# A change to a kernel

A Trainium2 kernel in raw Bass. Each change is traced through the code before it is run; then its result is given, and at the end why.

## The inputs

The reference program's inputs, by name, type and shape:

~~~text
x: float32 [64, 64, 1024]
itok_B_78_3631: int32 [64]
itok_B_0_7: int32 [64]
itok_B_2182_4065: int32 [64]
_lenS: int32 [64]
L0_cond_log_dt: float32 [64]
L0_cond_C: float32 [64, 64, 2]
L0_cond_log_A_real: float32 [64, 64]
L0_cond_A_imag: float32 [64, 64]
L0_cond_D: float32 [64]
L1_cond_W_sess: float32 [8, 64, 128]
L1_cond_b_sess: float32 [8, 128]
L1_cond_W2: float32 [128, 64]
L1_cond_b2: float32 [64]
~~~

## The kernel

This version passes the check below.

~~~python
import math
from contextlib import ExitStack
import concourse.bass as bass
from concourse import mybir
F32 = mybir.dt.float32
F32R = mybir.dt.float32r
I32 = mybir.dt.int32
F16 = mybir.dt.float16
ALU = mybir.AluOpType
ACT = mybir.ActivationFunctionType
B, C, T = 64, 64, 1024
N = 64
HID, SESS = 128, 8
P = 128
HALF = T // 2
CH = T // P
DUOS = CH // 2
SPLIT = CH - 3
RAD = 32
KPAD = T + P
QUAD = 4
ROUNDS = C // QUAD
AHEAD = 2
GROUP = 8
BODIES = C // GROUP
PAIRS = C // 2
PG = GROUP // 2
STEPS = 2 * PAIRS
LEAD = 3
EARLY = C - 16
ZRING = 4
MAGIC = 1.5 * 2.0 ** 23
TURN = 6.283185
INV_TURN = 1.0 / (2.0 * math.pi)
LN2_HI = 0.693359375
LN2_LO = math.log(2.0) - LN2_HI
def need(eng, sem, value):
    if isinstance(value, int) and value <= 0:
        return
    eng.wait_ge(sem, value)
def build_program(nc, x, len1, sid, len2, chans, log_dt, cc, log_a, a_imag, dskip, w_sess, b_sess, w2, b2, out):
    kr = nc.dram_tensor("kr", (C, KPAD), F32, kind="Internal").ap()
    xcd = nc.dram_tensor("xcd", (B, C, T), F32, kind="Internal").ap()
    xc_rows = xcd.rearrange("b c t -> (b c) t")
    out_rows = out.rearrange("b c t -> (b c) t")
    toeplitz = bass.AP(kr.tensor, 0, [[KPAD, C], [1, P], [1, T]])
    def chunk_rows(rows, q, h, g):
        view = bass.AP(rows.tensor, 0, [[2 * T, PAIRS], [T, 2], [P, 2], [C * T, B], [2 * P, DUOS], [1, P]])
        return view[bass.ds(q, 1), h, g ^ h].rearrange("q b m t -> (q b) m t")
    ctx = ExitStack()
    with ctx:
        def sb(name, shape, dt=F32):
            return ctx.enter_context(nc.sbuf_tensor(name, shape, dt))
        def sem(name):
            return ctx.enter_context(nc.semaphore(name))
        ident = sb("ident", [P, P])
        row_t = sb("row_t", [P, T], F16)
        len1_i = sb("len1_i", [P, 1], I32)
        duo_t = sb("duo_t", [P, DUOS, P], F16)
        limit = sb("limit", [P, 2])
        sids = sb("sids", [1, B], I32)
        cols = sb("cols", [P, PAIRS, 4])
        w2_s = sb("w2_s", [HID, C])
        b2_col = sb("b2_col", [P, 1])
        ones = sb("ones", [P, P])
        duo_i = sb("duo_i", [P, DUOS, P], I32)
        chan_i = sb("chan_i", [P, 1], I32)
        chan_of = sb("chan_of", [P, 1])
        ints = sb("ints", [P, 3, B], I32)
        ints_f = sb("ints_f", [P, 3, B])
        sess_i = sb("sess_i", [SESS, 1], I32)
        sess_of = sb("sess_of", [SESS, 1])
        onehot = sb("onehot", [SESS, B])
        bs = sb("bs", [SESS, HID])
        la = sb("la", [C, N])
        ai = sb("ai", [C, N])
        ccs = sb("ccs", [C, N, 2])
        ld = sb("ld", [C, 1])
        power = sb("power", [C, 1], I32)
        tiny = sb("tiny", [C, 4])
        dt_c = sb("dt_c", [C, 1])
        small = sb("small", [C, 18, N])
        stack = sb("stack", [C, 4, P])
        zrow = sb("zrow", [C, P])
        exps_i = sb("exps_i", [P, 2, RAD], I32)
        exps = sb("exps", [P, 2, RAD])
        par = sb("par", [P, 4, C])
        phase = sb("phase", [P, 4])
        mag = sb("mag", [P, 2, C, RAD])
        turns = sb("turns", [P, 2, QUAD, RAD])
        nearest = sb("nearest", [P, 3, QUAD, RAD])
        wave = sb("wave", [P, 3, QUAD, RAD])
        e1 = sb("e1", [P, QUAD, RAD])
        e2 = sb("e2", [P, QUAD, RAD])
        dplace = sb("dplace", [P, ROUNDS, RAD])
        krow = sb("krow", [P, RAD])
        xin = sb("xin", [P, PG, 2, DUOS, P])
        wf = sb("wf", [P, GROUP, T])
        wh = sb("wh", [P, 4, T], F32R)
        wl = sb("wl", [P, 4, T], F32R)
        xh = sb("xh", [P, 2, 2, CH * B], F32R)
        xl = sb("xl", [P, 2, 2, CH * B], F32R)
        xf = sb("xf", [P, 2, 2, CH * B])
        yst = sb("yst", [P, 2, 2, DUOS, P])
        xc = sb("xc", [P, PG, T])
        hid = sb("hid", [P, 2, 2, HALF])
        tmask = sb("tmask", [P, 2, HALF], F16)
        z = sb("z", [P, ZRING, T])
        wb = sb("wb", [P, PAIRS, HID])
        row_i = xc[:, PG - 1, :].bitcast(I32)
        ps_t = ctx.enter_context(nc.psum_tensor("ps_t", [P, 2, 512], F32))
        ps_y = ctx.enter_context(nc.psum_tensor("ps_y", [P, 4, 512], F32))
        ps_k = ctx.enter_context(nc.psum_tensor("ps_k", [P, 2, 512], F32))
        ps_o = ps_t
        ps_row = ps_k
        ps_h = ps_y[:].rearrange("p (s b) t -> p s b t", b=2)
        in_ld = sem("in_ld")
        in_la = sem("in_la")
        in_ai = sem("in_ai")
        in_len1 = sem("in_len1")
        in_ints = sem("in_ints")
        in_sids = sem("in_sids")
        in_late = sem("in_late")
        in_d = sem("in_d")
        ident_done = sem("ident_done")
        iota_done = sem("iota_done")
        exps_done = sem("exps_done")
        d_zero = sem("d_zero")
        chain = sem("chain")
        abs_done = sem("abs_done")
        red_half = sem("red_half")
        sin_half = sem("sin_half")
        stack_done = sem("stack_done")
        par_t = sem("par_t")
        par_done = sem("par_done")
        mag_arg = [sem(f"mag_arg{n}") for n in range(2)]
        mag_done = sem("mag_done")
        maker = sem("maker")
        wave_arg = sem("wave_arg")
        wave_done = sem("wave_done")
        sum_done = sem("sum_done")
        e_done = sem("e_done")
        k_done = sem("k_done")
        krow_done = sem("krow_done")
        k_pad = sem("k_pad")
        k_stored = sem("k_stored")
        onehot_done = sem("onehot_done")
        bias_mm = sem("bias_mm")
        limit_done = sem("limit_done")
        tables_done = sem("tables_done")
        x_loaded = [sem(f"x_loaded{n}") for n in range(PG)]
        w_loaded = [sem(f"w_loaded{n}") for n in range(PG)]
        w_first = sem("w_first")
        early_rows = sem("early_rows")
        late_first = sem("late_first")
        late_rest = sem("late_rest")
        xt_done = sem("xt_done")
        xh_done = sem("xh_done")
        xl_done = sem("xl_done")
        wh_done = sem("wh_done")
        wl_done = sem("wl_done")
        conv_done = sem("conv_done")
        y_done = sem("y_done")
        x_added = sem("x_added")
        last_added = sem("last_added")
        y_last = sem("y_last")
        y_stored = [sem(f"y_stored{n}") for n in range(2)]
        xc_loaded = [sem(f"xc_loaded{n}") for n in range(PG)]
        wb_loaded = sem("wb_loaded")
        wb_masked = sem("wb_masked")
        row_done = sem("row_done")
        mm1_done = sem("mm1_done")
        hid_done = sem("hid_done")
        mm2_done = sem("mm2_done")
        tmask_done = sem("tmask_done")
        z_done = sem("z_done")
        out_done = sem("out_done")
        last_out = sem("last_out")
        stored = [sem(f"stored{n}") for n in range(ZRING)]
        block = ctx.enter_context(nc.Block())
        def bodies_of(eng, body):
            body(0)
            with eng.Fori(1, BODIES - 1) as i:
                body(i)
            body(BODIES - 1)
        def makes(i):
            return not isinstance(i, int) or i < BODIES - 1
        def pair_exists(i, k):
            return not isinstance(i, int) or PG * i + k < PAIRS
        MAKER = 5
        def angles(eng, own_engine, j):
            TT, TS = own_engine.tensor_tensor, own_engine.tensor_scalar
            own = par[:, 0, bass.ds(j * QUAD, QUAD)]
            need(eng, e_done, j * 1)
            TT(turns[:], own.unsqueeze(1).unsqueeze(3).to_broadcast([P, 2, QUAD, RAD]),
               exps[:].unsqueeze(2).to_broadcast([P, 2, QUAD, RAD]), ALU.mult).then_inc(maker, 1)
            eng.wait_ge(maker, j * MAKER + 1)
            TS(nearest[:, 0:2], turns[:], phase[:, 0:1], MAGIC, ALU.add, ALU.add).then_inc(maker, 1)
            TS(nearest[:, 2], turns[:, 1], phase[:, 1:2], MAGIC, ALU.add, ALU.add).then_inc(maker, 1)
        first_channels, other_channels = slice(0, AHEAD * QUAD), slice(AHEAD * QUAD, C)
        def decay_arguments(own_engine, n):
            own = (first_channels, other_channels)[n]
            count = own.stop - own.start
            own_engine.tensor_tensor(
                mag[:, :, own, :], par[:, 1, own].unsqueeze(1).unsqueeze(3).to_broadcast([P, 2, count, RAD]),
                exps[:].unsqueeze(2).to_broadcast([P, 2, count, RAD]), ALU.mult).then_inc(mag_arg[n], 1)
        @block.sync
        def _(sp):
            sp.dma_start(ld[:], log_dt.rearrange("(h a) -> h a", a=1)).then_inc(in_ld, 16)
            sp.dma_start(la[:], log_a).then_inc(in_la, 16)
            def load_w(i, k):
                if k % 2 == 0:
                    sp.wait_ge(k_stored, i * 32 + (16 * (k // 2) + 16))
                src = toeplitz[bass.ds(i * GROUP + 2 * k, 2)].rearrange("h s c -> s h c")
                sp.dma_start(wf[:, 2 * (k % PG):2 * (k % PG) + 2, :], src).then_inc(w_loaded[k % PG], 16)
            def store_kernels(j):
                sp.wait_ge(krow_done, j + 1)
                sp.dma_start(kr[bass.ds(j * QUAD, QUAD), 0:T].rearrange("h (a b) -> h a b", b=RAD),
                             krow[:]).then_inc(k_stored, 16)
            def store_channel(i, k, h):
                last = isinstance(i, int) and i == BODIES - 1 and k == PG - 1
                if last and h == 1:
                    sp.wait_ge(last_added, 1)
                else:
                    sp.wait_ge(x_added, i * GROUP + (2 * k + h + 1))
                for g in range(2):
                    sp.dma_start(chunk_rows(xcd, i * PG + k, h, g), yst[g * B:(g + 1) * B, k % 2, h]
                                 ).then_inc(y_last if last else y_stored[k % 2], 16)
            def store_y(i, k):
                for h in range(2):
                    store_channel(i, k, h)
            def load_weights(i, k):
                for b in range(2):
                    s = sp.value_load(sids[0:1, bass.ds(i * GROUP + (2 * k + b), 1)], min_val=0, max_val=SESS - 1)
                    sp.dma_start(wb[b * C:(b + 1) * C, bass.ds(i * PG + k, 1), :].rearrange("c q n -> c (q n)"),
                                 w_sess[bass.ds(s, 1)].rearrange("s c n -> (s c) n")).then_inc(wb_loaded, 16)
            xc_pairs = xc_rows.rearrange("(q b c) t -> b c q t", b=2, c=C)
            def load_rows(b, channels, pairs, done):
                sp.dma_start(xc[b * C + channels.start:b * C + channels.stop, pairs, :], xc_pairs[b, channels, pairs, :]
                             ).then_inc(done, 16)
            def load_first_x(k):
                for h in range(2):
                    for g in range(2):
                        sp.dma_start(xin[g * B:(g + 1) * B, k, h], chunk_rows(x, k, h, g)).then_inc(x_loaded[k], 16)
            load_first_x(0)
            sp.wait_ge(d_zero, 1)
            for q in range(QUAD):
                sp.dma_start(dplace[RAD * (q + 1) - 1:RAD * (q + 1), :, RAD - 1:RAD],
                             bass.AP(dskip.tensor, q, [[C, 1], [QUAD, ROUNDS], [1, 1]]),
                             allow_slow_non_contiguous=True).then_inc(in_d, 16)
            sp.dma_start(kr[:, T:KPAD], zrow[:]).then_inc(k_pad, 16)
            sp.dma_start(len1_i[:], bass.AP(len1.tensor, 0, [[0, 2], [1, B], [1, 1]])).then_inc(in_len1, 16)
            load_first_x(1)
            sp.wait_ge(k_pad, 16)
            store_kernels(0)
            sp.wait_ge(k_stored, 16)
            sp.dma_start(wf[:, 0, :], toeplitz[0]).then_inc(w_first, 16)
            sp.dma_start(wf[:, 1, :], toeplitz[1]).then_inc(w_loaded[0], 16)
            load_w(0, 1)
            store_kernels(1)
            load_first_x(2)
            for n, v in enumerate((len2, chans, sid)):
                sp.dma_start(ints[:, n, :], bass.AP(v.tensor, 0, [[0, P], [1, B]])).then_inc(in_ints, 16)
            sp.dma_start(sids[:], sid.rearrange("(a b) -> a b", a=1)).then_inc(in_sids, 16)
            sp.dma_start(bs[:], b_sess).then_inc(in_late, 16)
            sp.dma_start(w2_s[:], w2).then_inc(in_late, 16)
            sp.dma_start(b2_col[:], bass.AP(b2.tensor, 0, [[0, 2], [1, C], [1, 1]])).then_inc(in_late, 16)
            def body1(i):
                for k in range(PG):
                    if pair_exists(i, k + 2):
                        load_w(i, k + 2)
                    if not (isinstance(i, int) and (i == 0 and k == 0 or i == BODIES - 1 and k == PG - 1)):
                        store_y(i - (k == 0), (k - 1) % PG)
                    if k % 2 == 1 and makes(i):
                        store_kernels(i * 2 + (k // 2 + AHEAD))
                    if isinstance(i, int) and i == 0 and k == 0:
                        sp.wait_ge(in_sids, 16)
                    elif k == 0:
                        sp.wait_ge(wb_loaded, i * (GROUP * 16))
                    load_weights(i, k)
                    if isinstance(i, int) and i == BODIES - 1 and k == 1:
                        sp.wait_ge(tables_done, 1)
                        for n in range(2):
                            sp.wait_ge(y_stored[n], 64 * (EARLY // 4))
                        for b in range(2):
                            load_rows(b, slice(0, EARLY), slice(0, PG), early_rows)
            bodies_of(sp, body1)
            store_y(BODIES - 1, PG - 2)
            store_y(BODIES - 1, PG - 1)
            sp.wait_ge(y_stored[0], 64 * (PAIRS // 2))
            sp.wait_ge(y_stored[1], 64 * (PAIRS // 2 - 1))
            sp.wait_ge(y_last, 64)
            for b in range(2):
                load_rows(b, slice(EARLY, C), slice(0, 1), late_first)
            for b in range(2):
                load_rows(b, slice(EARLY, C), slice(1, PG), late_rest)
            def load_pair(q):
                need(sp, out_done, 2 * (q - PG) + 2)
                sp.dma_start(xc[:, q % PG, :], xc_rows[q * P:(q + 1) * P, :]).then_inc(xc_loaded[q % PG], 16)
            def store_pair(q):
                sp.wait_ge(out_done, 2 * q + 2)
                sp.dma_start(out_rows[q * P:(q + 1) * P, :], z[:, q % ZRING, :]).then_inc(stored[q % ZRING], 16)
            for q in range(PAIRS):
                if q + PG < PAIRS:
                    load_pair(q + PG)
                if q + 1 < PAIRS:
                    store_pair(q)
            for n in range(2):
                sp.wait_ge(out_done if n == 0 else last_out, STEPS - 1 if n == 0 else 1)
                half = slice(n * HALF, (n + 1) * HALF)
                sp.dma_start(out_rows[(PAIRS - 1) * P:PAIRS * P, half], z[:, (PAIRS - 1) % ZRING, half]
                             ).then_inc(stored[(PAIRS - 1) % ZRING], 16)
            for n in range(ZRING):
                sp.wait_ge(stored[n], 16 * (PAIRS // ZRING + (n == (PAIRS - 1) % ZRING)))
        @block.gpsimd
        def _(pool):
            nc.gpsimd.memset(dplace[:], 0.0)
            nc.gpsimd.memset(zrow[:], 0.0).then_inc(d_zero, 1)
            nc.gpsimd.memset(ones[:], 1.0).then_inc(ident_done, 1)
            pool.wait_ge(ident_done, 1)
            nc.gpsimd.affine_select(out=ident[:], in_=ones[:], compare_op=ALU.is_equal, fill=0.0, base=0,
                                    pattern=[[-1, P]], channel_multiplier=1).then_inc(ident_done, 1)
            nc.gpsimd.iota(exps_i[:, 0, :], pattern=[[-1, RAD]], base=RAD - 1, channel_multiplier=0).then_inc(iota_done, 1)
            nc.gpsimd.iota(exps_i[:, 1, :], pattern=[[-RAD, RAD]], base=RAD * (RAD - 1),
                           channel_multiplier=0).then_inc(iota_done, 1)
            nc.gpsimd.iota(duo_i[:], pattern=[[2 * P, DUOS], [1, P]], base=0, channel_multiplier=0).then_inc(iota_done, 1)
            nc.gpsimd.iota(row_i, pattern=[[1, T]], base=0, channel_multiplier=0).then_inc(iota_done, 1)
            for n in range(2):
                pool.wait_ge(iota_done, 4 + n)
                nc.gpsimd.iota(chan_i[n * C:(n + 1) * C, :], pattern=[[0, 1]], base=0,
                               channel_multiplier=1).then_inc(iota_done, 1)
            pool.wait_ge(iota_done, 6)
            nc.gpsimd.iota(sess_i[:], pattern=[[0, 1]], base=0, channel_multiplier=1).then_inc(iota_done, 1)
            pool.wait_ge(iota_done, 2)
            nc.gpsimd.tensor_copy(exps[:], exps_i[:]).then_inc(exps_done, 1)
            pool.wait_ge(exps_done, 1)
            pool.wait_ge(par_done, 1)
            pool.wait_ge(chain, 1)
            angles(pool, nc.gpsimd, 0)
            decay_arguments(nc.gpsimd, 1)
            pool.wait_ge(mag_arg[1], 1)
            def mask_weights(i):
                own = bass.ds(i * PG, PG)
                pool.wait_ge(wb_loaded, i * (GROUP * 16) + GROUP * 16)
                nc.gpsimd.tensor_tensor(wb[:, own, :], wb[:, own, :],
                                        cols[:, own, 2:3].to_broadcast([P, PG, HID]), ALU.mult
                                        ).then_inc(wb_masked, 1)
            def body1(i):
                if not (isinstance(i, int) and i == 0):
                    pool.wait_ge(tables_done, 1)
                    mask_weights(i - 1)
                for k in range(GROUP):
                    if isinstance(i, int) and i == BODIES - 1 and k == GROUP - 1:
                        break
                    pool.wait_ge(y_done, i * GROUP + (k + 1))
                    own = yst[:, (k // 2) % 2, k % 2]
                    nc.gpsimd.tensor_tensor(own, own, xin[:, k // 2, k % 2], ALU.add
                                            ).then_inc(x_added, 1)
            bodies_of(pool, body1)
            mask_weights(BODIES - 1)
            for k in range(STEPS - 1):
                pool.wait_ge(z_done, k + 1)
                m, half = k // 2, slice((k % 2) * HALF, (k % 2 + 1) * HALF)
                nc.gpsimd.tensor_tensor(z[:, m % ZRING, half], z[:, m % ZRING, half], xc[:, m % PG, half], ALU.add
                                        ).then_inc(out_done, 1)
        @block.scalar
        def _(act):
            def load_x(i, k):
                need(act, x_added, i * GROUP + 2 * (k - PG + 1))
                for h in range(2):
                    for g in range(2):
                        act.dma_start(xin[g * B:(g + 1) * B, k % PG, h], chunk_rows(x, i * PG + k, h, g)
                                     ).then_inc(x_loaded[k % PG], 16)
            act.dma_start(ai[:], a_imag).then_inc(in_ai, 16)
            act.dma_start(ccs[:], cc).then_inc(in_ai, 16)
            act.wait_ge(in_la, 16)
            nc.scalar.activation(small[:, 0, :], la[:], ACT.Exp).then_inc(abs_done, 1)
            act.wait_ge(red_half, 1)
            nc.scalar.activation(small[:, 5, :], small[:, 1, :], ACT.Tanh, scale=0.5).then_inc(sin_half, 1)
            nc.scalar.activation(small[:, 6:8, :], small[:, 3:5, :], ACT.Sin, scale=TURN).then_inc(sin_half, 1)
            def waves(j):
                act.wait_ge(wave_arg, j * 2 + 1)
                nc.scalar.activation(wave[:, 0:2], wave[:, 0:2], ACT.Sin, scale=-TURN, bias=phase[:, 2:3]
                                     ).then_inc(wave_done, 1)
                act.wait_ge(wave_arg, j * 2 + 2)
                nc.scalar.activation(wave[:, 2], wave[:, 2], ACT.Sin, scale=-TURN, bias=phase[:, 3:4]
                                     ).then_inc(wave_done, 1)
            def decays(n):
                own = (first_channels, other_channels)[n]
                act.wait_ge(mag_arg[n], 1)
                nc.scalar.activation(mag[:, :, own, :], mag[:, :, own, :], ACT.Exp).then_inc(mag_done, 1)
            def split_x(i, k):
                act.wait_ge(xt_done, i * PG + (k + 1))
                need(act, conv_done, i * GROUP + (2 * k - 2))
                nc.scalar.copy(xf[:, k % 2], ps_t[:])
                nc.scalar.copy(xh[:, k % 2], ps_t[:]).then_inc(xh_done, 1)
            act.wait_ge(par_t, 1)
            nc.scalar.copy(par[:, 0:2], ps_k[:, 1, 0:2 * C].rearrange("p (q h) -> p q h", q=2)).then_inc(par_done, 1)
            decays(0)
            waves(0)
            split_x(0, 0)
            waves(1)
            def split_w(i, k):
                if isinstance(i, int) and i == 0 and k == 0:
                    act.wait_ge(w_first, 16)
                else:
                    act.wait_ge(w_loaded[(k // 2) % PG], i * 16 + (16 * (k // GROUP) + 16))
                need(act, conv_done, i * GROUP + (k // 2 * 2 - 2))
                nc.scalar.copy(wh[:, k % 4, P:], wf[:, k % GROUP, P:]).then_inc(wh_done, 1)
            for h in range(2):
                split_w(0, h)
            decays(1)
            def body1(i):
                for k in range(PG):
                    if pair_exists(i, k + 2) and not (isinstance(i, int) and i == 0 and k == 0):
                        load_x(i, k + 2)
                    if pair_exists(i, k + 1):
                        split_x(i, k + 1)
                        split_w(i, 2 * (k + 1))
                        if k % 2 == 0 and makes(i):
                            waves(i * 2 + (k // 2 + AHEAD))
                        split_w(i, 2 * (k + 1) + 1)
            bodies_of(act, body1)
            act.wait_ge(k_done, ROUNDS)
            act.wait_ge(krow_done, ROUNDS)
            act.wait_ge(tables_done, 1)
            nc.scalar.copy(ps_row[:], row_t[:].rearrange("p (n t) -> p n t", n=2)).then_inc(row_done, 1)
            for k in range(STEPS):
                act.wait_ge(mm1_done, k + 1)
                need(act, mm2_done, k - 1)
                for b in range(2):
                    nc.scalar.activation(hid[:, k % 2, b, :], ps_h[:, k % 2, b, :], ACT.Gelu,
                                         bias=cols[:, k // 2, b:b + 1]).then_inc(hid_done, 1)
        @block.vector
        def _(dve):
            steps = [0]
            def link(ins):
                steps[0] += 1
                ins.then_inc(chain, 1)
                dve.wait_ge(chain, steps[0])
            for n, v in enumerate((0.25, 0.0)):
                part = slice(n * N, (n + 1) * N)
                nc.vector.memset(phase[part, 0:1], v)
                nc.vector.memset(phase[part, 1:2], v + 0.25)
                nc.vector.memset(phase[part, 2:3], v * TURN)
                last = nc.vector.memset(phase[part, 3:4], (v + 0.25) * TURN)
            link(last)
            s = [small[:, n, :] for n in range(18)]
            c_re, c_im = ccs[:, :, 0], ccs[:, :, 1]
            TT, TS, STT = nc.vector.tensor_tensor, nc.vector.tensor_scalar, nc.vector.scalar_tensor_tensor
            def reduce(j):
                dve.wait_ge(maker, j * MAKER + 2)
                STT(wave[:, 0:2], nearest[:, 0:2], MAGIC, turns[:], ALU.subtract, ALU.subtract).then_inc(wave_arg, 1)
                dve.wait_ge(maker, j * MAKER + 3)
                STT(wave[:, 2], nearest[:, 2], MAGIC, turns[:, 1], ALU.subtract, ALU.subtract).then_inc(wave_arg, 1)
            whole, rem, poly = tiny[:, 0:1], tiny[:, 1:2], tiny[:, 2:3]
            dve.wait_ge(in_ld, 16)
            link(TS(whole, ld[:], 1.0 / math.log(2.0), MAGIC, ALU.mult, ALU.add))
            link(TS(whole, whole, -MAGIC, -126.0, ALU.add, ALU.max))
            link(STT(rem, whole, -LN2_HI, ld[:], ALU.mult, ALU.add))
            link(STT(rem, whole, -LN2_LO, rem, ALU.mult, ALU.add))
            TS(power[:], whole, 127.0, 2.0 ** 23, ALU.add, ALU.mult)
            link(TS(poly, rem, 1.0 / math.factorial(7), None, ALU.mult))
            for n in range(6, 0, -1):
                link(STT(poly, poly, 1.0 / math.factorial(n), rem, ALU.add, ALU.mult))
            link(STT(dt_c[:], poly, 1.0, power[:].bitcast(F32), ALU.add, ALU.mult))
            dve.wait_ge(in_ai, 32)
            dve.wait_ge(abs_done, 1)
            TS(s[1], s[0], dt_c[:], -1.0, ALU.mult, ALU.mult)
            link(TS(s[2], ai[:], dt_c[:], INV_TURN, ALU.mult, ALU.mult))
            TS(s[8], s[2], 0.5, MAGIC, ALU.mult, ALU.add)
            link(TS(s[10], s[2], 0.5, 0.25, ALU.mult, ALU.add))
            TS(s[9], s[10], MAGIC, -MAGIC, ALU.add, ALU.add)
            link(TS(s[8], s[8], -MAGIC, None, ALU.add))
            STT(s[3], s[2], 0.5, s[8], ALU.mult, ALU.subtract)
            TT(s[4], s[10], s[9], ALU.subtract).then_inc(red_half, 1)
            for n in range(2):
                part = slice(n * N, (n + 1) * N)
                nc.vector.tensor_copy(stack[:, 0, part], s[2])
                nc.vector.tensor_copy(stack[:, 1, part], s[1]).then_inc(stack_done, 1)
            TT(s[11], s[0], s[0], ALU.mult)
            TT(s[12], ai[:], ai[:], ALU.mult)
            TT(s[13], c_re, s[0], ALU.mult)
            TT(s[14], c_im, ai[:], ALU.mult)
            TT(s[15], c_re, ai[:], ALU.mult)
            link(TT(s[16], c_im, s[0], ALU.mult))
            TT(s[11], s[11], s[12], ALU.add)
            TT(s[14], s[14], s[13], ALU.subtract)
            link(TT(s[15], s[15], s[16], ALU.add))
            nc.vector.reciprocal(s[11], s[11])
            dve.wait_ge(sin_half, 1)
            link(TS(s[12], s[5], -1.0, 1.0, ALU.mult, ALU.add))
            nc.vector.reciprocal(s[12], s[12])
            STT(s[17], s[14], 2.0, s[11], ALU.mult, ALU.mult)
            link(STT(s[10], s[15], -2.0, s[11], ALU.mult, ALU.mult))
            link(STT(s[13], s[5], 2.0, s[12], ALU.mult, ALU.mult))
            dve.wait_ge(exps_done, 1)
            dve.wait_ge(par_done, 1)
            decay_arguments(nc.vector, 0)
            dve.wait_ge(sin_half, 2)
            STT(s[14], s[6], 2.0, s[6], ALU.mult, ALU.mult)
            link(STT(s[15], s[6], 2.0, s[7], ALU.mult, ALU.mult))
            STT(s[8], s[13], 1.0, s[14], ALU.add, ALU.mult)
            link(STT(s[16], s[13], 1.0, s[15], ALU.add, ALU.mult))
            link(TT(s[12], s[13], s[8], ALU.subtract))
            TT(s[3], s[17], s[12], ALU.mult)
            TT(s[4], s[10], s[16], ALU.mult)
            TT(s[5], s[17], s[16], ALU.mult)
            link(TT(s[6], s[10], s[12], ALU.mult))
            TT(stack[:, 2, 0:N], s[3], s[4], ALU.subtract)
            TT(stack[:, 2, N:P], s[4], s[3], ALU.subtract)
            TT(stack[:, 3, 0:N], s[5], s[6], ALU.add).then_inc(stack_done, 1)
            STT(stack[:, 3, N:P], s[5], -1.0, s[6], ALU.mult, ALU.subtract).then_inc(stack_done, 1)
            reduce(0)
            dve.wait_ge(par_t, 2)
            nc.vector.tensor_copy(par[:, 2:4], ps_k[:, 1, 2 * C:4 * C].rearrange("p (q h) -> p q h", q=2)
                                  ).then_inc(par_done, 1)
            dve.wait_ge(par_done, 2)
            def factors(j):
                hs = bass.ds(j * QUAD, QUAD)
                dve.wait_ge(wave_done, j * 2 + 2)
                need(dve, k_done, j * 1)
                for n in (1, 2):
                    TT(wave[:, n], wave[:, n], par[:, n + 1, hs].unsqueeze(2).to_broadcast([P, QUAD, RAD]), ALU.mult
                       ).then_inc(maker, 1)
                TT(e1[:], wave[:, 0], mag[:, 0, hs, :], ALU.mult)
                dve.wait_ge(maker, j * MAKER + 5)
                TT(wave[:, 1], wave[:, 1], wave[:, 2], ALU.add).then_inc(sum_done, 1)
                dve.wait_ge(sum_done, j + 1)
                TT(e2[:], wave[:, 1], mag[:, 1, hs, :], ALU.mult).then_inc(e_done, 1)
            def finish_kernels(j):
                dve.wait_ge(k_done, j + 1)
                need(dve, k_stored, j * 16)
                TT(krow[:], ps_k[:, 0, 0:RAD], dplace[:, bass.ds(j, 1), :].rearrange("p j b -> p (j b)"), ALU.add
                   ).then_inc(krow_done, 1)
            def split_x(i, k):
                dve.wait_ge(xh_done, i * PG + (k + 1))
                nc.vector.tensor_tensor(xl[:, k % 2], ps_t[:], xh[:, k % 2], ALU.subtract).then_inc(xl_done, 1)
            dve.wait_ge(mag_done, 1)
            factors(0)
            dve.wait_ge(in_d, 64)
            finish_kernels(0)
            dve.wait_ge(exps_done, 1)
            angles(dve, nc.vector, 1)
            reduce(1)
            split_x(0, 0)
            factors(1)
            finish_kernels(1)
            dve.wait_ge(in_len1, 16)
            nc.vector.tensor_copy(duo_t[:], duo_i[:])
            for n in range(2):
                for g in range(2):
                    TS(limit[g * B:(g + 1) * B, n:n + 1], len1_i[g * B:(g + 1) * B, :], -float(P * (g != n)), None,
                       ALU.add).then_inc(limit_done, 1)
            def tables():
                dve.wait_ge(in_ints, 48)
                nc.vector.tensor_copy(row_t[:], row_i)
                nc.vector.tensor_copy(chan_of[:], chan_i[:])
                nc.vector.tensor_copy(sess_of[:], sess_i[:])
                link(nc.vector.tensor_copy(ints_f[:], ints[:]))
                TS(onehot[:], ints_f[0:SESS, 2, :], sess_of[:], None, ALU.is_equal).then_inc(onehot_done, 1)
                for n in range(2):
                    part = slice(n * C, (n + 1) * C)
                    own = ints_f[part].rearrange("p v (q b) -> p v q b", b=2)
                    nc.vector.tensor_copy(cols[part, :, 3], own[:, 0, :, n])
                    last = TS(cols[part, :, 2], own[:, 1, :, n], chan_of[part, :], None, ALU.is_gt)
                link(last)
            def split_w(i, k):
                dve.wait_ge(wh_done, i * GROUP + (k + 1))
                nc.vector.tensor_tensor(wl[:, k % 4, P:], wf[:, k % GROUP, P:], wh[:, k % 4, P:],
                                        ALU.subtract).then_inc(wl_done, 1)
            def keep_y(i, k):
                need(dve, y_stored[(k // 2) % 2], i * 128 + 64 * (k // 4))
                nc.vector.scalar_tensor_tensor(
                    yst[:, (k // 2) % 2, k % 2].rearrange("p m t -> p (m t)"), duo_t[:].rearrange("p m t -> p (m t)"),
                    limit[:, k % 2:k % 2 + 1], ps_y[:, k % 4, ::-1],
                    ALU.is_lt, ALU.mult).then_inc(y_done, 1)
            def keep_pair(i, k):
                for h in range(2):
                    dve.wait_ge(conv_done, i * GROUP + (2 * k + h + 1))
                    keep_y(i, 2 * k + h)
            for h in range(2):
                split_w(0, h)
            dve.wait_ge(limit_done, 4)
            def body1(i):
                for k in range(PG):
                    j = i * 2 + (k // 2 + AHEAD)
                    if k % 2 == 0 and makes(i):
                        angles(dve, nc.vector, j)
                        reduce(j)
                    if pair_exists(i, k + 1):
                        split_x(i, k + 1)
                    if pair_exists(i, k + 1):
                        split_w(i, 2 * (k + 1))
                    if k % 2 == 0 and makes(i):
                        if isinstance(i, int) and i == 0 and k == 0:
                            dve.wait_ge(mag_done, 2)
                        factors(j)
                    if k % 2 == 1 and makes(i):
                        finish_kernels(j)
                    if pair_exists(i, k + 1):
                        split_w(i, 2 * (k + 1) + 1)
                    keep_pair(i, k)
                    if isinstance(i, int) and i == 0 and k == 0:
                        tables()
                    if isinstance(i, int) and i == 0 and k == 2:
                        dve.wait_ge(bias_mm, 1)
                        nc.vector.tensor_copy(cols[:, :, 0:2], ps_k[:, 1, 0:B].rearrange("p (q b) -> p q b", b=2)
                                              ).then_inc(tables_done, 1)
            bodies_of(dve, body1)
            dve.wait_ge(y_done, C)
            TT(yst[:, 1, 1], yst[:, 1, 1], xin[:, PG - 1, 1], ALU.add).then_inc(last_added, 1)
            dve.wait_ge(in_late, 48)
            dve.wait_ge(tables_done, 1)
            dve.wait_ge(row_done, 1)
            def time_mask(k):
                need(dve, z_done, k - 1)
                nc.vector.tensor_scalar(tmask[:, k % 2, :], ps_row[:, k % 2, :], cols[:, k // 2, 3:4], None, ALU.is_lt
                                        ).then_inc(tmask_done, 1)
            time_mask(0)
            for k in range(STEPS):
                m, half = (k // 2) % ZRING, slice((k % 2) * HALF, (k % 2 + 1) * HALF)
                if k + 1 < STEPS:
                    time_mask(k + 1)
                dve.wait_ge(mm2_done, k + 1)
                dve.wait_ge(tmask_done, k + 1)
                if k % 2 == 0:
                    need(dve, stored[m], 16 * (k // (2 * ZRING)))
                nc.vector.scalar_tensor_tensor(z[:, m, half], ps_o[:, k % 2, :], b2_col[:], tmask[:, k % 2, :],
                                               ALU.add, ALU.mult).then_inc(z_done, 1)
            dve.wait_ge(z_done, STEPS)
            last = (PAIRS - 1) % ZRING
            TT(z[:, last, HALF:], z[:, last, HALF:], xc[:, PG - 1, HALF:], ALU.add).then_inc(last_out, 1)
        @block.tensor
        def _(pe):
            def transpose_x(i, k):
                need(pe, xl_done, i * PG + k)
                pe.wait_ge(x_loaded[k % PG], i * 64 + (64 * (k // PG) + 64))
                for h in range(2):
                    for m in range(DUOS):
                        to = m if h == 0 else DUOS - 1 - m
                        last = nc.tensor.transpose(ps_t[:, h, to * P:(to + 1) * P], xin[:, k % PG, h, m, :], ident[:])
                last.then_inc(xt_done, 1)
            def kernels(j):
                pe.wait_ge(e_done, j + 1)
                need(pe, krow_done, j * 1)
                for q in range(QUAD):
                    last = nc.tensor.matmul(ps_k[RAD * q:RAD * (q + 1), 0, 0:RAD], e2[:, q, :], e1[:, q, :],
                                            start=True, stop=True)
                last.then_inc(k_done, 1)
            pe.wait_ge(ident_done, 2)
            transpose_x(0, 0)
            for n in range(2):
                pe.wait_ge(stack_done, 2 * n + 2)
                if n == 1:
                    pe.wait_ge(par_done, 1)
                for q in (2 * n, 2 * n + 1):
                    last = nc.tensor.transpose(ps_k[:, 1, q * C:(q + 1) * C], stack[:, q, :], ident[0:C, 0:C])
                last.then_inc(par_t, 1)
            kernels(0)
            kernels(1)
            pe.wait_ge(xl_done, 1)
            for _ in range(5):
                nc.tensor.matmul(ps_y[:, 3, :], ident[:], xf[:, 0, 0, :], start=True, stop=True)
            def conv(i, k):
                xs = k % 2
                pe.wait_ge(xl_done, i * PG + (k + 1))
                need(pe, y_done, i * GROUP + (2 * k - 2))
                def lags(w, n, c, duos):
                    own = w[:, n, :].rearrange("p (m v t) -> p m v t", v=2, t=P)
                    return own[:, (c + 1) // 2:(c + 1) // 2 + duos, (c + 1) % 2, :]
                def duo_product(h, c):
                    duos = (CH - c) // 2
                    dst = ps_y[:, 2 * (k % 2) + h, 0:duos * P].rearrange("p (m t) -> p m t", t=P)
                    cols = slice(c * B, (c + 2) * B) if h == 0 else slice((CH - 2 - c) * B, (CH - c) * B)
                    if c >= SPLIT:
                        return nc.tensor.matmul(dst, xf[:, xs, h, cols], lags(wf, 2 * k + h, c, duos),
                                                start=False, stop=(c == CH - 2))
                    for t, (w, v) in enumerate(((wh, xh), (wl, xh), (wh, xl))):
                        last = nc.tensor.matmul(dst, v[:, xs, h, cols], lags(w, (2 * k + h) % 4, c, duos),
                                                start=(c == 0 and t == 0), stop=False)
                    return last
                for h in range(2):
                    pe.wait_ge(wl_done, i * GROUP + (2 * k + h + 1))
                    duo_product(h, 0)
                for h in range(2):
                    first = slice(0, B) if h == 0 else slice((CH - 1) * B, CH * B)
                    nc.tensor.matmul(
                        ps_y[(1 - h) * B:(2 - h) * B, 2 * (k % 2) + h, :].rearrange("p (m t) -> p m t", t=P),
                        xf[:, xs, h, first], lags(wf, 2 * k + h, -1, DUOS), start=False, stop=False)
                for h in range(2):
                    for c in range(1, CH - 1):
                        last = duo_product(h, c)
                    last.then_inc(conv_done, 1)
            def body1(i):
                for k in range(PG):
                    if pair_exists(i, k + 1):
                        transpose_x(i, k + 1)
                    if k % 2 == 1 and makes(i):
                        kernels(i * 2 + (k // 2 + AHEAD))
                    conv(i, k)
                    if isinstance(i, int) and i == 0 and k == 1:
                        pe.wait_ge(onehot_done, 1)
                        pe.wait_ge(in_late, 48)
                        nc.tensor.matmul(ps_k[:, 1, 0:B], bs[:], onehot[:], start=True, stop=True).then_inc(bias_mm, 1)
            bodies_of(pe, body1)
            pe.wait_ge(xl_done, PAIRS)
            for _ in range(8):
                nc.tensor.matmul(ps_o[:, 0, :], ident[:], xf[:, 0, 0, :], start=True, stop=True)
            pe.wait_ge(y_done, C)
            pe.wait_ge(wb_masked, BODIES - 1)
            def hidden(k):
                q, half = k // 2, slice((k % 2) * HALF, (k % 2 + 1) * HALF)
                need(pe, hid_done, 2 * (k - 2) + 2)
                if k % 2 == 0 and q == PAIRS - PG:
                    pe.wait_ge(wb_masked, BODIES)
                if k % 2 == 0 and q < PG:
                    pe.wait_ge(early_rows, 32)
                    pe.wait_ge(late_first if q == 0 else late_rest, 32)
                elif k % 2 == 0:
                    pe.wait_ge(xc_loaded[q % PG], 16 * (q // PG))
                for b in range(2):
                    own = slice(b * C, (b + 1) * C)
                    last = nc.tensor.matmul(ps_h[:, k % 2, b, :], wb[own, q, :], xc[own, q % PG, half],
                                            start=True, stop=True)
                last.then_inc(mm1_done, 1)
            def outputs(k):
                pe.wait_ge(hid_done, 2 * k + 2)
                need(pe, z_done, k - 1)
                for b in range(2):
                    last = nc.tensor.matmul(ps_o[b * C:(b + 1) * C, k % 2, :], w2_s[:], hid[:, k % 2, b, :],
                                            start=True, stop=True)
                last.then_inc(mm2_done, 1)
            for k in range(2):
                hidden(k)
            for k in range(STEPS):
                outputs(k)
                if k + 2 < STEPS:
                    hidden(k + 2)
_INS = ["x", "itok_B_78_3631", "itok_B_0_7", "itok_B_2182_4065", "_lenS", "L0_cond_log_dt", "L0_cond_C",
        "L0_cond_log_A_real", "L0_cond_A_imag", "L0_cond_D", "L1_cond_W_sess", "L1_cond_b_sess", "L1_cond_W2",
        "L1_cond_b2"]
def kernel(**inputs):
    import numpy as np
    import concourse.bacc as bacc
    from concourse.bass_utils import run_bass_kernel_spmd
    nc = bacc.Bacc("TRN2", target_bir_lowering=False, num_devices=1, dynamic_dma_scratch_size=8192)
    arrays, args = {}, []
    for name in _INS:
        a = np.ascontiguousarray(inputs[name])
        arrays[f"in_{name}"] = a
        args.append(nc.dram_tensor(f"in_{name}", a.shape, mybir.dt.from_np(a.dtype), kind="ExternalInput").ap())
    args.append(nc.dram_tensor("out_0", (B, C, T), F32, kind="ExternalOutput").ap())
    x, len1, sid, len2, chans, log_dt, cc, log_a, a_imag, dskip, w_sess, b_sess, w2, b2, out = args
    build_program(nc, x, len1, sid, len2, chans, log_dt, cc, log_a, a_imag, dskip, w_sess, b_sess, w2, b2, out)
    r = run_bass_kernel_spmd(nc, [arrays], core_ids=[0])
    return r.results[0]["out_0"]
~~~

## The check

Each version is built for the chip and then run in the instruction-level simulator with its race detector on. The run must end, and the outputs must be finite and agree with the reference within bounds. A version can fail by a data race, a semaphore race, a deadlock, NaN or inf, wrong values, a read of memory that it has not written, or a refusal by the build. The simulator fills memory that was never written with NaN and refuses most reads of bytes that still belong to an earlier tile.

## Change 1, to the kernel above

~~~diff
--- before.py
+++ after.py
@@ -103,10 +103,11 @@
         xf = sb("xf", [P, 2, 2, CH * B])
         yst = sb("yst", [P, 2, 2, DUOS, P])
         xc = sb("xc", [P, PG, T])
-        hid = sb("hid", [P, 2, 2, HALF])
+        hid = wf[:, 4:6].rearrange("p k (b t) -> p k b t", b=2)
         tmask = sb("tmask", [P, 2, HALF], F16)
         z = sb("z", [P, ZRING, T])
         wb = sb("wb", [P, PAIRS, HID])
+        ws = sb("ws", [P, SESS, HID])
         row_i = xc[:, PG - 1, :].bitcast(I32)
         ps_t = ctx.enter_context(nc.psum_tensor("ps_t", [P, 2, 512], F32))
         ps_y = ctx.enter_context(nc.psum_tensor("ps_y", [P, 4, 512], F32))
@@ -166,7 +167,7 @@
         y_last = sem("y_last")
         y_stored = [sem(f"y_stored{n}") for n in range(2)]
         xc_loaded = [sem(f"xc_loaded{n}") for n in range(PG)]
-        wb_loaded = sem("wb_loaded")
+        in_ws = sem("in_ws")
         wb_masked = sem("wb_masked")
         row_done = sem("row_done")
         mm1_done = sem("mm1_done")
@@ -229,11 +230,6 @@
             def store_y(i, k):
                 for h in range(2):
                     store_channel(i, k, h)
-            def load_weights(i, k):
-                for b in range(2):
-                    s = sp.value_load(sids[0:1, bass.ds(i * GROUP + (2 * k + b), 1)], min_val=0, max_val=SESS - 1)
-                    sp.dma_start(wb[b * C:(b + 1) * C, bass.ds(i * PG + k, 1), :].rearrange("c q n -> c (q n)"),
-                                 w_sess[bass.ds(s, 1)].rearrange("s c n -> (s c) n")).then_inc(wb_loaded, 16)
             xc_pairs = xc_rows.rearrange("(q b c) t -> b c q t", b=2, c=C)
             def load_rows(b, channels, pairs, done):
                 sp.dma_start(xc[b * C + channels.start:b * C + channels.stop, pairs, :], xc_pairs[b, channels, pairs, :]
@@ -264,6 +260,8 @@
             sp.dma_start(sids[:], sid.rearrange("(a b) -> a b", a=1)).then_inc(in_sids, 16)
             sp.dma_start(bs[:], b_sess).then_inc(in_late, 16)
             sp.dma_start(w2_s[:], w2).then_inc(in_late, 16)
+            for b in range(2):
+                sp.dma_start(ws[b * C:(b + 1) * C], w_sess.rearrange("s c n -> c s n")).then_inc(in_ws, 16)
             sp.dma_start(b2_col[:], bass.AP(b2.tensor, 0, [[0, 2], [1, C], [1, 1]])).then_inc(in_late, 16)
             def body1(i):
                 for k in range(PG):
@@ -273,11 +271,6 @@
                         store_y(i - (k == 0), (k - 1) % PG)
                     if k % 2 == 1 and makes(i):
                         store_kernels(i * 2 + (k // 2 + AHEAD))
-                    if isinstance(i, int) and i == 0 and k == 0:
-                        sp.wait_ge(in_sids, 16)
-                    elif k == 0:
-                        sp.wait_ge(wb_loaded, i * (GROUP * 16))
-                    load_weights(i, k)
                     if isinstance(i, int) and i == BODIES - 1 and k == 1:
                         sp.wait_ge(tables_done, 1)
                         for n in range(2):
@@ -339,16 +332,20 @@
             angles(pool, nc.gpsimd, 0)
             decay_arguments(nc.gpsimd, 1)
             pool.wait_ge(mag_arg[1], 1)
-            def mask_weights(i):
-                own = bass.ds(i * PG, PG)
-                pool.wait_ge(wb_loaded, i * (GROUP * 16) + GROUP * 16)
-                nc.gpsimd.tensor_tensor(wb[:, own, :], wb[:, own, :],
-                                        cols[:, own, 2:3].to_broadcast([P, PG, HID]), ALU.mult
-                                        ).then_inc(wb_masked, 1)
+            def pick_weights(i, k):
+                pair = bass.ds(i * PG + k, 1)
+                for b in range(2):
+                    own = slice(b * C, (b + 1) * C)
+                    own_sid = pool.value_load(sids[0:1, bass.ds(i * GROUP + (2 * k + b), 1)], min_val=0, max_val=SESS - 1)
+                    nc.gpsimd.tensor_tensor(wb[own, pair, :], ws[own, bass.ds(own_sid, 1), :],
+                                            cols[own, pair, 2:3].to_broadcast([C, 1, HID]), ALU.mult
+                                            ).then_inc(wb_masked, 1)
+                    pool.wait_ge(wb_masked, i * GROUP + (2 * k + b + 1))
             def body1(i):
                 if not (isinstance(i, int) and i == 0):
                     pool.wait_ge(tables_done, 1)
-                    mask_weights(i - 1)
+                    pool.wait_ge(in_sids, 16)
+                    pool.wait_ge(in_ws, 32)
                 for k in range(GROUP):
                     if isinstance(i, int) and i == BODIES - 1 and k == GROUP - 1:
                         break
@@ -356,8 +353,14 @@
                     own = yst[:, (k // 2) % 2, k % 2]
                     nc.gpsimd.tensor_tensor(own, own, xin[:, k // 2, k % 2], ALU.add
                                             ).then_inc(x_added, 1)
+                    if k % 2 == 1 and not (isinstance(i, int) and i == 0):
+                        pool.wait_ge(x_added, i * GROUP + (k + 1))
+                        pick_weights(i - 1, k // 2)
             bodies_of(pool, body1)
-            mask_weights(BODIES - 1)
+            pool.wait_ge(x_added, C - 1)
+            pick_weights(BODIES - 2, PG - 1)
+            for k in range(PG):
+                pick_weights(BODIES - 1, k)
             for k in range(STEPS - 1):
                 pool.wait_ge(z_done, k + 1)
                 m, half = k // 2, slice((k % 2) * HALF, (k % 2 + 1) * HALF)
@@ -708,12 +711,12 @@
             for _ in range(8):
                 nc.tensor.matmul(ps_o[:, 0, :], ident[:], xf[:, 0, 0, :], start=True, stop=True)
             pe.wait_ge(y_done, C)
-            pe.wait_ge(wb_masked, BODIES - 1)
+            pe.wait_ge(wb_masked, (BODIES - 1) * GROUP)
             def hidden(k):
                 q, half = k // 2, slice((k % 2) * HALF, (k % 2 + 1) * HALF)
                 need(pe, hid_done, 2 * (k - 2) + 2)
                 if k % 2 == 0 and q == PAIRS - PG:
-                    pe.wait_ge(wb_masked, BODIES)
+                    pe.wait_ge(wb_masked, B)
                 if k % 2 == 0 and q < PG:
                     pe.wait_ge(early_rows, 32)
                     pe.wait_ge(late_first if q == 0 else late_rest, 32)
~~~

### Trace

1. The diff, hunk by hunk.
 - `hid` stops being a buffer and becomes a view of `wf[:, 4:6]`. `ws` [P, 8, 128] F32 is added.
 - Semaphore `wb_loaded` is replaced by `in_ws`.
 - SP: `load_weights` is removed.
 - SP: two DMAs fill `ws` before the `b2_col` load.
 - SP body: the waits on `in_sids` and `wb_loaded` go, with the call.
 - Pool: `mask_weights` becomes `pick_weights(i, k)`. It touches `sids`, `ws`, `cols`, `wb` and `wb_masked`.
 - Pool body: waits on `in_sids` and `in_ws` arrive, and after odd k a wait on `x_added` and a pick. The tail picks the remaining pairs.
 - PE: the `wb_masked` thresholds become 56 and 64.

2. Shape and space. `wf[:, 4:6]` is [P, 2, 1024] F32, and the split of 1024 into b=2 gives [P, 2, 2, 512], which is the old `hid` shape and dtype. Both uses are `hid[:, k % 2, b, :]`, plain indexing. The old `hid` took 8192 bytes a partition and `ws` takes 4096, so the total falls. This closes.

3. Is `wf[:, 4:6]` still live when Gelu writes it? Slots 4 and 5 are pair 2 of a body, in the last body channels 60 and 61. Its readers are ACT `split_w`, DVE `split_w` and PE `conv` (directly, in the lag -1 and `c >= SPLIT` matmuls).
 - ACT writes `hid` only after `act.wait_ge(mm1_done, k + 1)`. The increment rides on the last matmul of `hidden(k)`, which stands after every `conv` on PE. The Trainium skill's tensor engine page says MATMULs start and complete in program order, so the conv reads are over. PE also passes `pe.wait_ge(y_done, C)` first, and DVE's `keep_y` follows `conv_done` of each channel.
 - The DVE reads are covered because `conv` waits `wl_done` at `i * GROUP + (2 * k + h + 1)`. ACT's own reads are covered by `wh_done`, which DVE waits for before `wl`.

4. Does a late DMA land on the view? The last writer of slots 4:6 is the load of pair 30, issued as `load_w(7, 2)` in the last body at k=0. ACT waits for its `w_loaded[2]` before `split_w`, and that feeds the chain of step 3. `load_w(7, 3)` writes slots 6:8. Indices 4 and 5 are rejected by `pair_exists`. No later load exists, so this closes as well.

5. `hid` reuse between steps: ACT waits `mm2_done >= k - 1` before writing slot k % 2, which is the end of `outputs(k - 2)`. PE waits `hid_done >= 2k + 2` before reading. The two slots occupy separate `wf` rows 4 and 5.

6. The `ws` loads. The destination `ws[0:64]` and then `ws[64:128]` is [64, 8, 128]. The source is `w_sess` (s, c, n) viewed as (c, s, n), [64, 8, 128]. The innermost runs of 128 floats are contiguous. Partitions come from dim 0 of the destination. Both increment `in_ws` by 16 and the only wait is for 32, the full total, so no partial count is trusted. The three `in_late` increments still sum to 48.

7. Removed waits on SP. Did something else lean on `wb_loaded` or `in_sids`?
 - `sids` is now read on Pool only, after `pool.wait_ge(in_sids, 16)`.
 - The reuse of `wf` slots rests on `store_channel`'s `x_added` waits: at iteration k-1, `store_y` has waited for pair k-2, so the load at iteration k of a slot last held by pair k-2 is behind its conv.
 - The read of `row_i` in `xc` against `load_rows` is held by `sp.wait_ge(tables_done, 1)`, still there, and the `y_stored` waits beside it remain.
 - `wb` has no DMA writer any more, so nothing waits for one.
 No remaining reference to `wb_loaded` is left.

8. Pick indices. Body 0 picks nothing. Body 1 picks (0,0), (0,1), (0,2), (0,3) after k = 1, 3, 5, 7. Body 6 picks (5,0..3). Body 7 picks (6,0..2) after k = 1, 3, 5 and breaks at k=7. The tail picks (6,3) and then (7,0..3). All 32 pairs are picked once, in ascending order. The batch index is `i * GROUP + 2k + b` = 2q + b with q = 4i + k, as in the removed `load_weights`.

9. `wb_masked` counts. `pick_weights(i, k)` waits `i*8 + 2k + b + 1`: (0,0) waits 1 and 2, (0,3) waits 7 and 8, (6,3) waits 55 and 56, and (7,3) waits 63 and 64. Each comes after the matching single increment on the same queue. PE's first threshold is 7 * 8 = 56, which covers pairs 0..27; the second, at q = 28, is `B` = 64. `hidden(0)` therefore meets written `wb` rows, both halves included.

10. `x_added` waits on Pool. In body i after k the count is `i*8 + k + 1`: body 1, k=1 has 8 + 2 = 10 adds. The last body issues adds for k = 0..6, so the total is 56 + 7 = 63 and `pool.wait_ge(x_added, C - 1)` is met. The 64th add is DVE's, on `last_added`.

11. Can Pool's new waits make a cycle? `in_ws` and `in_sids` come from SP DMAs issued before SP's bodies; SP had only waited on early kernel work such as `krow_done`. `tables_done` was waited for at the same point before. It needs DVE body 0, k=2, and `bias_mm` from PE after conv of pair 1. DVE's `keep_y` there needs no stores beyond `y_stored`, which SP issues from body 0's adds, made before Pool reaches body 1. The picks wait only on Pool's own increments. PE's threshold 56 depends on Pool, whose remaining bodies need `y_done` only up to 63, raised without `wb_masked`. No cycle appears.

12. Operand legality. `wb[own, pair, :]` is [64, 1, 128], `ws[own, bass.ds(own_sid, 1), :]` is [64, 1, 128], and `cols[own, pair, 2:3]` broadcasts from [64, 1, 1]. All are F32 in SBUF at start partition 0 or 64, and Pool touches no PSUM. `own_sid` is bounded 0..7 against SESS = 8. The dynamic index lies on a free dimension. `value_load` moves from SP to Pool; the Trainium skill does not say which engines offer it, and the printed lines show no limit. Its call count is 8 + 6 + 2 + 8 = 24, against 24 on SP before.

13. Data seen by the picks. `cols[..., 2]` is written by DVE in `tables()`, before the `link(last)` wait and the later `tables_done`, so Pool's wait covers it. Does a GPSIMD core read another core's fresh output? The GPSIMD page of the Trainium skill warns about that. Here `ws` and `cols` do not come from a preceding Pool instruction, and each core stays in its own partitions. The values are weight times mask for the session, the same product as before.

14. Weighing. The riskiest new access is the Gelu write into `wf[:, 4:6]`. It closes at `act.wait_ge(mm1_done, k + 1)`, behind PE's in-order conv and `pe.wait_ge(y_done, C)`. The picks, counts and DMA totals agree. The residue is how the builder takes `value_load` on Pool. The forecast is a pass.

Verdict before the run: it passes the check (chance of passing: 88 in 100).

### Result

The version passed the check.

## Why change 1 passed

A near version failed with a data race:

~~~text
RaceCondition: Serialization hazard (Pool instruction with Q7 core 4 reading SBUF partitions 64-79 then Pool instruction with Q7 core 0 reading SBUF partitions 64-79): the earlier instruction is Pool instruction #31 and engine Pool is only synchronized with Pool instructions through #27 when the current instruction issues; two Q7 cores both reading, or both writing, the same 16 SBUF partitions at the same time can corrupt data and hang the Pool engine (seen on trn2 hardware). Make the Pool engine wait for the earlier instruction's completion before it issues the current one.
Earlier instruction:
[cut]
~~~

From that version to this one:

~~~diff
--- before.py
+++ after.py
@@ -341,4 +341,5 @@
                                             cols[own, pair, 2:3].to_broadcast([C, 1, HID]), ALU.mult
                                             ).then_inc(wb_masked, 1)
+                    pool.wait_ge(wb_masked, i * GROUP + (2 * k + b + 1))
             def body1(i):
                 if not (isinstance(i, int) and i == 0):
@@ -354,6 +355,8 @@
                                             ).then_inc(x_added, 1)
                     if k % 2 == 1 and not (isinstance(i, int) and i == 0):
+                        pool.wait_ge(x_added, i * GROUP + (k + 1))
                         pick_weights(i - 1, k // 2)
             bodies_of(pool, body1)
+            pool.wait_ge(x_added, C - 1)
             pick_weights(BODIES - 2, PG - 1)
             for k in range(PG):
~~~

The easiest place to break is the pick for `b == 1`, whose operands start at partition 64. The rule, from the message: two Q7 cores must not both read, or both write, the same 16 partitions at once. Cores are counted from the operand's start, so core 0 of that pick reads 64-79. The full-width add before it reads 64-79 with core 4. Pool's issue order does not hold core 0 back until core 4 is done.

`pool.wait_ge(x_added, i * GROUP + (k + 1))` does, and before the tail `pool.wait_ge(x_added, C - 1)`. The last body issues k = 0..6, so the count is 56 + 7 = 63, exactly `C - 1`. The near version lacked these two waits and the `wb_masked` wait inside the pick. Its message names core 4 first and core 0 second on 64-79, and says Pool was synchronized only through #27 while #31 was the earlier instruction. The printed part of the message does not name the two instructions, but in the code only a `b == 1` pick is a Pool instruction that reads from a start at partition 64, and the full-width Pool instructions among which the picks stand are the adds, so the pair is an add and a `b == 1` pick after it.

The opposite order, a `b == 1` pick and then a full-width add, is closed by `pool.wait_ge(wb_masked, i * GROUP + (2 * k + b + 1))`; dropping that line alone is not run. The old `mask_weights` spanned 128 partitions from 0, so its cores matched the adds.

`hid` in `wf[:, 4:6]` is safe behind `mm1_done`.

On a chip. No chip run of this version is shown, and a pass in the simulator leaves that open.

The trace in hindsight. The forecast was right. Steps 3, 4, 9 and 10 carried it: the alias of `hid` and the counts 56, 63 and 64 recompute correctly. Step 13 is false: "each core stays in its own partitions". The `b == 1` pick starts at 64, so its core 0 serves 64-79, which core 4 serves in a full-width add. The step asked only about fresh output, never about two cores reading the same partitions, so the purpose of the added Pool waits was missed; steps 9 to 11 treated them as counts and cycle risks only. Step 12 left `value_load` on Pool open as unknown builder behaviour; the pass settles that it builds and runs in the simulator.

To carry over. When a full-width Pool instruction is mixed with one starting at partition 64, recount which Q7 core serves each 16 partitions from each operand's start, and check that Pool waits for completion between them in both orders.
